# A change to a kernel

A Trainium2 kernel in raw Bass. Each change is traced through the code before it is run; then its result is given, and at the end why.

## The inputs

From the reference program:

~~~python
kernel_name = 'mk_vit_tower_d1_tok_img1024_r4_d0eb12'
~~~

The reference program's inputs, by name, type and shape:

~~~text
x: float32 [8, 3, 256, 256]
L0_tok_scharr: float32 [2, 1, 3, 3]
L0_attn_Wq: float32 [256, 256]
L0_attn_bq: float32 [256]
L0_attn_Wk: float32 [256, 256]
L0_attn_bk: float32 [256]
L0_attn_Wv: float32 [256, 256]
L0_attn_bv: float32 [256]
L0_attn_Wp: float32 [16, 16]
L0_ffn_ln_gamma: float32 [256]
L0_ffn_ln_beta: float32 [256]
L0_ffn_fc1_q: int32 [256, 1024]
L0_ffn_fc1_scales: float32 [2, 1024]
L0_ffn_fc1_bias: float32 [1024]
L0_ffn_fc2_q: int32 [1024, 256]
L0_ffn_fc2_scales: float32 [8, 256]
L0_ffn_fc2_bias: float32 [256]
~~~

## The kernel

This version passes the check below. Parts that the changes do not touch are left out, as marked.

~~~python
import concourse.bass as bass
from concourse import mybir
from contextlib import ExitStack
def vit_tower_kernel(nc, x, scharr, Wq, bq, Wk, bk, Wv, bv, Wp, ln_gamma, ln_beta,
                     fc1_q, fc1_scales, fc1_bias, fc2_q, fc2_scales, fc2_bias, out):
    fp32 = mybir.dt.float32
    fp32r = mybir.dt.float32r
    i32 = mybir.dt.int32
    ALU = mybir.AluOpType
    ACT = mybir.ActivationFunctionType
    AX = mybir.AxisListType
    P = 128
    B, C, N, E = x.shape
    NT = N // P
    KE = E // P
    D = Wp.shape[0]
    HEADS = E // D
    HPT = P // D
    F = fc1_q.shape[1]
    FT = F // P
    PAIRS = B // 2
    COLS = 2 * N
    EPS = 1e-5
    GRAY = (0.2989, 0.587, 0.114)
# ... lines 25 to 37 stand in the diff
    PBUF = 11
    OBUF = 6
    KB = 1024
    base = (nc.sbuf_base + 63) // 64 * 64
    def at(name, kb, shape, dt):
        size = 4
        for n in shape[1:]:
            size *= n
        assert base + int(kb * KB) + size <= nc.sbuf_usable_end, name
        return nc.alloc_sbuf_tensor_at(name, shape, dt, offset=base + int(kb * KB))
# ... lines 48 to 65 left out
    s_all = at("s_all", 18.25, [P, 18], fp32)
# ... lines 67 to 80 left out
    band_l = at("band_l", 84.75, [P, 3, 2, HALF], fp32r)
    halo_m = at("halo_m", 86.25, [HROWS, 3, 3], fp32)
    halo_p = at("halo_p", 86.3125, [HROWS, 2, 4, 3], fp32)
    halo_w = at("halo_w", 86.4375, [HROWS, 2, 4], fp32)
# ... lines 85 to 91 stand in the diff
    shift_a = at("shift_a", 86.9375, [P, 4], fp32)
    halo_b = at("halo_b", 97.25, [HROWS, NT, 2, P], fp32r)
    xt2_h = at("xt2_h", 89.25, [P, KE, COLS], fp32r)
    xt2_l = at("xt2_l", 93.25, [P, KE, COLS], fp32r)
    xn = at("xn", 99.25, [P, NT, 2, E], fp32)
    xt_h = at("xt_h", 103.25, [P, KE, COLS], fp32r)
    xt_l = at("xt_l", 107.25, [P, KE, COLS], fp32r)
# ... lines 99 to 101 left out
    wqk_l = at("wqk_l", 133.25, [P, KE, 3 * E], fp32r)
    bv2 = at("bv2", 139.25, [P, NT, E], fp32)
# ... lines 104 to 118 stand in the diff
    wp_rep = at("wp_rep", 172.5, [P, D], fp32)
    probs = at("probs", 43, [P, PBUF, NT * N], fp32)
# ... lines 121 to 134 left out
    osb = at("osb", 61, [P, 2, COLS], fp32)
    y_h = at("y_h", 143, [P, 2, FT, COLS], fp32r)
# ... lines 137 to 143 stand in the diff
    ctx = ExitStack()
    with ctx:
        def sem(name):
            return ctx.enter_context(nc.semaphore(name))
        bank = [ctx.enter_context(nc.psum_tensor(f"bank{r}", [P, COLS], fp32)) for r in range(8)]
# ... lines 149 to 152 left out
        s_halo_x = sem("halo_loaded")
        s_halo = [sem("halo_stacked0"), sem("halo_stacked1")]
# ... lines 155 to 163 left out
        s_zero = sem("zeroed")
        s_halom = sem("halo_mask_ready")
# ... lines 166 to 172 stand in the diff
        s_fold = sem("w_folded")
        s_wready = sem("qk_weights_ready")
        s_wvready = sem("v_weights_ready")
# ... lines 176 to 178 left out
        s_gray = sem("gray_summed")
        s_grayh = sem("gray_high_ready")
        s_glv = sem("gray_low_by_vector")
        s_glp = sem("gray_low_by_pool")
        s_edges = sem("edges_added")
        s_mv = sem("moments_ready")
        s_rstd = sem("rstd_ready")
        s_xn = sem("xn_ready")
# ... lines 187 to 213 left out
        s_f2 = sem("fc2_done")
# ... lines 215 to 238 stand in the diff
                r = (0, 1, 2, 3, 6, 7, 4, 5)[(n - fold_over) % 8]
            else:
                r = 4 + (n if n < fold_over else n - heads_begin) % 4
# ... lines 242 to 246 left out
        def wait_filled(eng, key):
            eng.wait_ge(s_fill[turn_at[key]], nth[key] + 1)
# ... lines 249 to 253 left out
        def filled(key):
# ... lines 255 to 261 stand in the diff
            b, i = s // UNITS, s % UNITS
            if i in (3, 7) and b + 1 < B:
# ... lines 264 to 294 left out
        ebank, before, held = {}, {}, {}
# ... lines 296 to 324 left out
        N3_READ = {n + 2: key for n, key in N3_MADE.items()}
# ... lines 326 to 341 stand in the diff
            def load_x(b):
                if b >= XBUF:
                    eng.wait_ge(s_gray, b - XBUF + 1)
                eng.dma_start(xr[:, b % XBUF], x[b].rearrange("c (t p) w -> p c t w", p=P)).then_inc(s_x[b % XBUF], 16)
            def store_qk(p, i):
                op, m = QKV[i]
                wait_read(eng, ("qkv", p, i))
                for part, src in enumerate((qk_h, qk_l)):
                    eng.dma_start(qk_dram[p, op, part, m * P:(m + 1) * P, :], src[:, i, :].bitcast(fp32)).then_inc(s_store[i], 16)
            def load_qk(p, m, k):
                r = p % 2
                op, slot, v = k // 6, k // 2 % 3, k % 2
                part = ((0, 1, 0), (0, 0, 1))[op][slot]
                dst = (qs, ks)[op]
                first = HALF * v + slot
                src = qk_dram[p, op, part, m * P:(m + 1) * P, :].rearrange("(u v d) t -> v d u t", v=2, d=D)[v]
# ... lines 358 to 361 left out
            def load_ffn(layer, part):
                q, sc, tiles = ((fc1_q, fc1_scales, KE), (fc2_q, fc2_scales, FT))[layer]
                lo, hi = (part % 2) * tiles // 2, (part % 2 + 1) * tiles // 2
                n = KE * F // tiles
                if part < 2:
                    src = q.rearrange("(k p) n -> p k n", p=P)[:, lo:hi]
                    eng.dma_start(wraw[:, lo * n:hi * n].rearrange("p (k n) -> p k n", k=hi - lo), src).then_inc(s_wraw, 16)
                else:
# ... lines 370 to 378 stand in the diff
            eng.dma_start(wp_rep[:], Wp.unsqueeze(0).broadcast_to([HPT, D, D])).then_inc(s_wpd, 16)
# ... lines 380 to 406 stand in the diff
                    load_qk(0, m, k)
            for i in range(4):
                store_qk(1, i)
            eng.wait_ge(s_glp, B - 2)
            eng.wait_ge(s_edges, NT * PAIRS)
            eng.wait_ge(s_wready, 4)
            eng.wait_ge(s_wvready, 1)
# ... lines 414 to 453 left out
        def _(eng):
            chain = [0]
            def link(ins):
# ... lines 457 to 475 stand in the diff
            for r in range(3):
                for q in (0, HALF):
                    half = masks[q:q + HALF, r]
                    eng.affine_select(out=half, in_=half, compare_op=ALU.not_equal, fill=1.0,
                                      base=1 - r, pattern=[[-1, HALF]], channel_multiplier=1).then_inc(s_masks, 1)
# ... lines 481 to 500 stand in the diff
                                   base=0, pattern=[[-D, HPT], [0, D]], channel_multiplier=1))
            eng.affine_select(out=diag, in_=diag, compare_op=ALU.is_ge, fill=0.0,
# ... lines 503 to 508 stand in the diff
                eng.wait_ge(s_grayh, b + 1)
                if p >= 2:
                    wait_filled(eng, ("tok", p - 2, 3))
                eng.tensor_tensor(gray_l[:, p % 2, :, b % 2, 1:E + 1], gray[:, b % 2],
                                  gray_h[:, p % 2, :, b % 2, 1:E + 1].bitcast(fp32), ALU.subtract).then_inc(s_glp, 1)
# ... lines 514 to 519 stand in the diff
                eng.tensor_tensor(shift_a[:, js], nmean_a[:, js], rstd[:, js], ALU.mult).then_inc(s_rstd, 1)
            def split_max(b, half):
                u = 2 * b + half
                wait_drained(eng, ("head", UNITS * b + 4 * half + 3, 1))
                if u >= 1:
                    wait_entry(eng, ("neg", (u - 1) // 2, (u - 1) % 2))
                src = negmax[:, b % 2, half * 4:(half + 1) * 4].rearrange("p u v t -> p v t u")
                hi, lo = ([negsplit[:, :, HALF * v + 4 * part:HALF * v + 4 * part + 4] for v in range(2)] for part in range(2))
# ... lines 528 to 591 left out
            def w2_step(i):
# ... lines 593 to 599 left out
                elif i in (1, 2):
                    h = slice((i - 1) * F // 2, i * F // 2)
                    link(eng.tensor_tensor(full[:, h], full[:, h], wscale[:, cols][:, h], ALU.mult))
                elif i == 3:
                    link(eng.tensor_scalar(w2h, full, 1.0, 0.0, ALU.mult, ALU.add))
# ... lines 605 to 633 stand in the diff
            for s in range(END):
                b = s // UNITS
                if s % UNITS == 1 and b + 1 < B:
# ... lines 637 to 662 left out
        def _(eng):
            chain = [0]
            def link(ins):
                chain[0] += 1
                ins.then_inc(s_dv, 1)
                eng.wait_ge(s_dv, chain[0])
            eng.memset(unused[:], 0.0).then_inc(s_cleared, 1)
            for c in (0, E - 1):
                eng.memset(halo[:].rearrange("p g t b e -> p (g t b) e")[:, :, c:c + 1].bitcast(fp32), 0.0).then_inc(s_border, 1)
            eng.memset(halo_b[:].bitcast(fp32), 0.0).then_inc(s_border, 1)
            for g in (gray_h, gray_l):
                for c in (0, E + 1):
# ... lines 675 to 690 stand in the diff
                                     op0=ALU.mult, op1=ALU.subtract).then_inc(s_band, 1)
            def gray_add(b):
                g = gray[:, b % 2]
                eng.wait_ge(s_gray0, b + 1)
                link(eng.scalar_tensor_tensor(out=g, in0=xr[:, b % XBUF, 1], scalar=GRAY[1], in1=g, op0=ALU.mult, op1=ALU.add))
                eng.scalar_tensor_tensor(out=g, in0=xr[:, b % XBUF, 2], scalar=GRAY[2], in1=g, op0=ALU.mult, op1=ALU.add).then_inc(s_gray, 1)
            def gray_low(b):
                p = b // 2
                eng.wait_ge(s_grayh, b + 1)
                eng.tensor_tensor(gray_l[:, p % 2, :, b % 2, 1:E + 1], gray[:, b % 2],
# ... lines 701 to 706 stand in the diff
                link(ins)
                link(eng.tensor_reduce(halo_w[:], halo_p[:], AX.X, ALU.add))
# ... lines 709 to 720 stand in the diff
                            dst = halo_b[:, t, half, HALF * k + col:HALF * k + col + 1]
                            eng.tensor_copy(dst, halo_ws[:, k, half:half + 1])
                for t in range(NT):
                    for k in range(2):
# ... lines 725 to 740 stand in the diff
            def weights(op):
                scale = Q_SCALE if op == 0 else 1.0
                eng.wait_ge(s_fold, op + 1)
                folded = bank[2 + op][:, :].rearrange("p (k n) -> p k n", k=KE)
                cols = slice(op * E, (op + 1) * E)
                link(eng.tensor_scalar(wqk_h[:, :, cols], folded, scale, None, ALU.mult))
                eng.scalar_tensor_tensor(out=wqk_l[:, :, cols], in0=folded, scalar=scale, in1=wqk_h[:, :, cols].bitcast(fp32),
                                         op0=ALU.mult, op1=ALU.subtract).then_inc(s_wready, 1)
                eng.wait_ge(s_fold, 3)
                eng.tensor_scalar(qk_bias[:, op], bank[0][:, KE * op:KE * (op + 1)], scale, None, ALU.mult).then_inc(s_wready, 1)
            def edges(p, t):
                wait_read(eng, ("tok", p, 2 * t))
                wait_read(eng, ("tok", p, 2 * t + 1))
                h = hid[:, p, t].rearrange("p b e -> p (b e)")
                eng.tensor_tensor(h, h, absd[:, t], ALU.add).then_inc(s_edges, 1)
            def moments(src, st, m, done, js=range(4)):
                for j in js:
                    ins = eng.bn_stats(st[:, j, :], src[:, j // 2, j % 2, :])
                link(ins)
                for j in js:
                    ins = eng.bn_aggr(m[:, j, :], st[:, j, :])
# ... lines 762 to 767 stand in the diff
                eng.wait_ge(s_hi, 6 * p + kf + 1)
                h, l = norms_of(p)
                eng.tensor_tensor(l[:, kf], turn_bank(key)[:, :], h[:, kf].bitcast(fp32), ALU.subtract).then_inc(freed(key), 1)
            def qkv_out(p, i):
                key = ("qkv", p, i)
                if QKV[i] is None:
                    b = 2 * p + i - 4
                    wait_filled(eng, key)
                    for t in range(NT):
                        dst = vals[:, b, t, 0:HEADS * VW].rearrange("p (h v) -> p h v", v=VW)[:, :, 0:D]
                        src = turn_bank(key)[:, t * E:(t + 1) * E].rearrange("p (h d) -> p h d", d=D)
# ... lines 779 to 787 left out
            def largest(k):
                b, u = k // UNITS, k % UNITS
                if b >= 2 and u % 4 == 0:
                    eng.wait_ge(s_split, 2 * (b - 2) + u // 4 + 1)
                for v in range(2):
                    key = ("head", k, v)
                    wait_entry(eng, key)
                    eng.tensor_reduce(negmax[:, b % 2, u, v], entry_bank(key)[:, :].rearrange("p (t k) -> p t k", t=NT),
                                      AX.X, ALU.max, negate=True).then_inc(s_done, 1)
# ... lines 797 to 822 left out
            def nt_parts(p, kf):
# ... lines 824 to 837 left out
                eng.tensor_tensor(nt_l[:, p % 2, kf], ntf[:, kf], nt_h[:, p % 2, kf].bitcast(fp32), ALU.subtract).then_inc(s_nt, 1)
            def y_low(n):
                p, f = n // FT, n % FT
                eng.wait_ge(s_silu, n + 1)
                eng.tensor_tensor(y_l[:, p % 2, f], yf[:, n % 2], y_h[:, p % 2, f].bitcast(fp32), ALU.subtract).then_inc(s_y, 1)
            def add_residual(p, j):
                h, b = j // 2, j % 2
                eng.wait_ge(s_f2, 4 * p + j + 1)
                eng.wait_ge(s_res, 4 * p + j + 1)
# ... lines 847 to 890 stand in the diff
                if s in (SLOTS - 1, SLOTS + 1):
                    copy_av((s - 3) // 2)
                if out_after(s):
                    if out_after(s)[0] == B - 1:
# ... lines 895 to 915 left out
        def _(eng):
            eng.wait_ge(s_cleared, 1)
            eng.activation(unused[:], unused[:], ACT.Copy)
            def gray_scale(b):
                eng.wait_ge(s_x[b % XBUF], 16 * (b // XBUF + 1))
                if 2 <= b < 4:
                    eng.wait_ge(s_glv, b - 1)
                elif b >= 4:
                    eng.wait_ge(s_glp, b - 3)
                eng.activation(gray[:, b % 2], xr[:, b % XBUF, 0], ACT.Copy, scale=GRAY[0]).then_inc(s_gray0, 1)
            def gray_high(b):
                p = b // 2
                eng.wait_ge(s_gray, b + 1)
# ... lines 929 to 934 stand in the diff
                    rows = slice(HALF * half, HALF * (half + 1))
                    wait_filled(eng, key)
                    eng.activation(hid[rows, p, t].rearrange("p b e -> p (b e)"), turn_bank(key)[0:HALF, :], ACT.Abs)
                    if p >= 1 and half == 0:
                        eng.wait_ge(s_edges, NT * (p - 1) + t + 1)
                    eng.activation(absd[rows, t], turn_bank(key)[HALF:P, :], ACT.Abs).then_inc(freed(key), 1)
            def tok_normalise(p, t):
                eng.wait_ge(s_rstd, NT * p + t + 1)
                if p >= 1 and t == 0:
                    wait_filled(eng, ("xt", p - 1, KE - 1))
                for j in (2 * t, 2 * t + 1):
                    ins = eng.activation(xn[:, j // 2, j % 2, :], hid[:, p, j // 2, j % 2, :], ACT.Identity, scale=rstd[:, j:j + 1],
                                         bias=shift_a[:, j:j + 1])
                ins.then_inc(s_xn, 1)
# ... lines 949 to 958 stand in the diff
                key = ("qkv", p, i)
# ... lines 960 to 963 left out
            def exp_head(n):
                eng.wait_ge(s_p2, n // 2 + 1)
                if n == 0:
                    eng.wait_ge(s_gray, B)
# ... lines 968 to 976 left out
            def copy_av(G):
                eng.wait_ge(s_av, G + 1)
                if G == 0:
                    wait_read(eng, ("qkv", PAIRS - 1, 5))
                eng.activation(otr_of(G), av[:, 0:N], ACT.Copy).then_inc(s_ot, 1)
            def silu(n):
                p, f = n // FT, n % FT
                src = bank[F1_BANKS[n % 3]][:, :]
# ... lines 985 to 987 left out
                eng.activation(y_h[:, p % 2, f], src, ACT.Silu, bias=b1col[:, f:f + 1])
# ... lines 989 to 1035 stand in the diff
                exp_head(2 * s + 1)
                if s % 2 == 1 and 3 <= s < SLOTS - 1:
# ... lines 1038 to 1045 left out
        def _(eng):
# ... lines 1047 to 1051 left out
            def tok(p, t):
                keys = [("tok", p, 2 * t + half) for half in range(2)]
                for key in keys:
                    wait_freed(eng, key)
                if t == 0:
                    if p == 0:
                        eng.wait_ge(s_glv, 2)
                    else:
                        eng.wait_ge(s_glp, 2 * p)
                dst = [turn_bank(key)[:, :].rearrange("p (b e) -> p b e", b=2) for key in keys]
                for dx in range(3):
                    for i, (w, g) in enumerate(((band_h, gray_h), (band_l, gray_h), (band_h, gray_l))):
                        for half in range(2):
# ... lines 1065 to 1078 stand in the diff
                               start=False, stop=True).then_inc(filled(key), 1)
            def keep_busy(n, dst):
                for i in range(n):
                    eng.transpose(dst[:, 0:P], ident[:], ident[:])
            def xt(p, kf):
                key = ("xt", p, kf)
                wait_freed(eng, key)
                if kf == 0:
                    eng.wait_ge(s_xn, NT * (p + 1))
                for b in range(2):
                    for t in range(NT):
                        c = (NT * b + t) * P
                        ins = eng.transpose(turn_bank(key)[:, c:c + P], xn[:, t, b, kf * P:(kf + 1) * P], ident[:])
                ins.then_inc(filled(key), 1)
# ... lines 1093 to 1210 left out
            def fc2(p, f, js=range(4)):
                eng.wait_ge(s_y, FT * p + f + 1)
                if f == 0 and p == 0:
                    eng.wait_ge(s_w2r, 4)
                    eng.wait_ge(s_exp, B * HEADS)
                    eng.wait_ge(s_ot, GROUPS)
                for j in js:
                    if f == 0 and p >= 1:
                        eng.wait_ge(s_osb, 4 * (p - 1) + j + 1)
                    rows = slice(j * P, (j + 1) * P)
                    ins = product(bank[4 + j][:, 0:E], [((y_h[:, p % 2, f, rows], y_l[:, p % 2, f, rows]), (w2_h[:, f], w2_l[:, f]))],
                                  more_after=f < FT - 1, first=f == 0)
# ... lines 1223 to 1230 stand in the diff
                tok(0, t)
            eng.wait_ge(s_wsrc, 32)
            for op in range(2):
                for m in range(KE):
# ... lines 1235 to 1253 left out
            def behind(*key):
                if key in NEG_AT:
# ... lines 1256 to 1279 stand in the diff
                if s % 2 == 0 and s + AHEAD < SLOTS:
# ... lines 1281 to 1314 left out
def kernel(**inputs):
# ... lines 1316 to 1321 left out
    for name in _INS:
        a = _np.ascontiguousarray(inputs[name])
        arrays[f"in_{name}"] = a
        args.append(nc.dram_tensor(f"in_{name}", a.shape, _mybir.dt.from_np(a.dtype), kind="ExternalInput").ap())
    args.append(nc.dram_tensor("out_0", (8, 256, 256), _mybir.dt.float32, kind="ExternalOutput").ap())
# ... lines 1327 to 1329 left out
~~~

## The check

Each version is built for the chip and then run in the instruction-level simulator with its race detector on. The run must end, and the outputs must be finite and agree with the reference within bounds. A version can fail by a data race, a semaphore race, a deadlock, NaN or inf, wrong values, a read of memory that it has not written, or a refusal by the build. The simulator fills memory that was never written with NaN and refuses most reads of bytes that still belong to an earlier tile.

## Change 1, to the kernel above

~~~diff
--- before.py
+++ after.py
@@ -25,13 +25,12 @@
     Q_SCALE = float(D) ** -0.5
     SPLIT = 3 * D
     HALF = P // 2
-    HROWS = 27
+    HROWS = 36
     NCOL = HALF + SPLIT
     UNITS = HEADS // 2
     VW = D + 1
     OROWS = 32
     SLOTS = B * UNITS
-    WARM = 18
     AHEAD = 10
     GROUPS = B * 4
     XBUF = 4
@@ -85,7 +84,6 @@
     halo_wh = at("halo_wh", 86.5, [HROWS, 2, 4], fp32r)
     halo_wl = at("halo_wl", 86.5625, [HROWS, 2, 4], fp32)
     halo_ws = at("halo_ws", 86.625, [HROWS, 2, 4], fp32)
-    second = at("second", 86.6875, [HROWS, 9], fp32)
     is_low = at("is_low", 86.75, [HROWS, 1], fp32)
     is_high = at("is_high", 86.8125, [HROWS, 1], fp32)
     nmean_a = at("nmean_a", 86.875, [P, 4], fp32)
@@ -104,15 +102,15 @@
     masks = at("masks", 141.25, [P, 3, HALF], fp32)
     qs = at("qs", 143, [P, 2, UNITS, COLS], fp32r)
     ks = at("ks", 175, [P, 2, UNITS, COLS], fp32r)
-    halo_x = at("halo_x", 143, [64, C, E], fp32)
-    halo_g = at("halo_g", 146, [64, E], fp32)
-    halo_h = at("halo_h", 147, [64, E], fp32r)
-    halo_l = at("halo_l", 148, [64, E], fp32r)
+    halo_x = at("halo_x", 143, [24, 2, C, E], fp32)
+    halo_g = at("halo_g", 149, [24, 2, E], fp32)
+    halo_hl = at("halo_hl", 173, [96, 2, E], fp32r)
     halo = at("halo", 191, [HROWS, 2, NT, 4, E], fp32r)
     wsrc = at("wsrc", 151, [P, 2, KE, E], fp32)
     wtr = at("wtr", 155, [P, 2, KE * E], fp32)
     gray = at("gray", 159, [P, 2, NT, E], fp32)
     absd = at("absd", 163, [P, NT, COLS], fp32)
+    band_t = at("band_t", 163, [P, 2, 3, 2, HALF], fp32)
     band = at("band", 167, [P, 3, 2, HALF], fp32)
     wv_src = at("wv_src", 170, [P, KE, E], fp32)
     wp_diag = at("wp_diag", 172, [P, P], fp32)
@@ -137,7 +135,7 @@
     y_l = at("y_l", 175, [P, 2, FT, COLS], fp32r)
     qk_dram = nc.dram_tensor("qk_parts", [PAIRS, 2, 2, E, COLS], fp32).ap()
     def norms_of(p):
-        return (xt2_h, xt2_l) if p == PAIRS - 1 else (xt_h, xt_l)
+        return (xt2_h, xt2_l) if p % 2 else (xt_h, xt_l)
     def otr_of(G):
         r = G % OBUF
         return otr_a[:, r] if r < 4 else otr_b[:, r - 4]
@@ -166,7 +164,11 @@
         s_border = sem("gray_borders_zeroed")
         s_pick = sem("pick_ready")
         s_band = sem("band_ready")
-        s_halo_g = sem("halo_split")
+        s_halo_z = sem("halo_parts_zeroed")
+        s_halo_0 = sem("halo_gray_begun")
+        s_halo_g = sem("halo_gray_ready")
+        s_halo_h = sem("halo_high_ready")
+        s_halo_l = sem("halo_low_ready")
         s_halo_b = sem("halo_bands_ready")
         s_wt = sem("w_transposed")
         s_wtc = sem("w_transpose_copied")
@@ -215,24 +217,18 @@
         s_osb = sem("out_rows_ready")
         s_out = [sem("out_stored0"), sem("out_stored1")]
         QKV = [(0, 0), (1, 0), (0, 1), (1, 1), None, None]
-        XT_LAST = (PAIRS - 2, 4)
-        turns = []
-        for p in range(-1, PAIRS):
-            if p + 1 < PAIRS:
-                turns.extend(("tok", p + 1, i) for i in range(2 if p >= 0 else 4))
-            if p >= 0:
-                if p + 1 < PAIRS:
-                    if p == 0:
-                        turns.extend(("tok", 1, i) for i in (2, 3))
-                    turns.extend(("xt", p, kf) for kf in range(KE))
-                for i in range(6):
-                    turns.append(("qkv", p, i))
-                    if i == 0 and 1 <= p < PAIRS - 1:
-                        turns.extend(("tok", p + 1, j) for j in (2, 3))
-                    if (p, i) == XT_LAST:
-                        turns.extend(("xt", p + 1, kf) for kf in range(KE))
+        TOK_AT = (1, 2)
+        XT_AT = 3
+        turns = [("tok", p, i) for p in range(2) for i in range(4)] + [("xt", 0, kf) for kf in range(KE)]
+        for p in range(PAIRS):
+            for i in range(6):
+                turns.append(("qkv", p, i))
+                if i in TOK_AT and p + 2 < PAIRS:
+                    turns.extend(("tok", p + 2, 2 * TOK_AT.index(i) + half) for half in range(2))
+                if i == XT_AT and p + 1 < PAIRS:
+                    turns.extend(("xt", p + 1, kf) for kf in range(KE))
         turn = {key: n for n, key in enumerate(turns)}
-        fold_over, heads_begin = turn["qkv", 0, 0], turn["tok", PAIRS - 1, 0]
+        fold_over, heads_begin = turn["qkv", 0, 0], turn["qkv", 1, 5]
         turn_at, nth, uses = {}, {}, [[] for r in range(8)]
         for n, key in enumerate(turns):
             if fold_over <= n < heads_begin:
@@ -255,7 +251,7 @@
             return s_fill[turn_at[key]]
         def freed(key):
             return s_free[turn_at[key]]
-        HEAD_AT = {("tok", 3, 1): 0, ("qkv", 2, 0): 1, ("tok", 3, 3): 2, ("qkv", 2, 2): 3, ("qkv", 2, 3): 4, ("qkv", 2, 5): 5,
+        HEAD_AT = {("qkv", 1, 5): 0, ("qkv", 2, 0): 1, ("qkv", 2, 1): 2, ("qkv", 2, 2): 3, ("qkv", 2, 3): 4, ("qkv", 2, 5): 5,
                    ("qkv", 3, 0): 6, ("qkv", 3, 1): 7, ("qkv", 3, 3): 8, ("qkv", 3, 4): 9}
         NEG_AT = {("qkv", 2, 5): 0, ("qkv", 3, 4): 1}
         def neg_after(s):
@@ -326,16 +322,15 @@
         def load_halo(eng, g):
             for r in range(3):
                 for t in range(NT):
-                    first = 32 * g + 4 * (NT * r + t)
+                    first = 4 * (NT * r + t)
                     row = (t * P + HALF - 1, t * P + HALF, P - t)[r]
-                    eng.dma_start(halo_x[first:first + 4], x[4 * g:4 * g + 4, :, row, :]).then_inc(s_halo_x, 16)
-        def stack_halo(eng, g, dx, parts=range(3)):
-            lo, hi = max(0, 1 - dx), E - max(0, dx - 1)
-            for part in parts:
-                src = (halo_h, halo_h, halo_l)[part]
-                first = 9 * part + dx
-                eng.dma_start(halo[first:first + 7:3, g, :, :, lo:hi].rearrange("r t b w -> r (t b) w").bitcast(fp32),
-                              src[32 * g:32 * g + 24, lo + dx - 1:hi + dx - 1].bitcast(fp32)).then_inc(s_halo[g], 16)
+                    eng.dma_start(halo_x[first:first + 4, g], x[4 * g:4 * g + 4, :, row, :]).then_inc(s_halo_x, 16)
+        def stack_halo(eng, g):
+            eng.wait_ge(s_halo_l, g + 1)
+            for dx in range(3):
+                lo, hi = max(0, 1 - dx), E - max(0, dx - 1)
+                eng.dma_start(halo[dx:dx + 34:3, g, :, :, lo:hi].rearrange("r t b w -> r (t b) w").bitcast(fp32),
+                              halo_hl[:, g, lo + dx - 1:hi + dx - 1].bitcast(fp32)).then_inc(s_halo[g], 16)
         block = ctx.enter_context(nc.Block())
         @block.sync
         def _(eng):
@@ -370,9 +365,7 @@
                     src = sc[lo:hi].rearrange("(a g) n -> a (g n)", a=1).broadcast_to([P, (hi - lo) * n])
                     eng.dma_start(wscale[:, lo * n:hi * n], src).then_inc(s_wraw, 16)
             eng.dma_start(s_all[:], scharr.rearrange("k o a b -> o (k a b)").broadcast_to([P, 18])).then_inc(s_scharr, 16)
-            load_x(0)
-            load_halo(eng, 0)
-            for b in range(1, 4):
+            for b in range(4):
                 load_x(b)
             eng.dma_start(wsrc[:, 0], Wq.rearrange("(k p) n -> p k n", p=P)).then_inc(s_wsrc, 16)
             eng.dma_start(wsrc[:, 1], Wk.rearrange("(k p) n -> p k n", p=P)).then_inc(s_wsrc, 16)
@@ -380,27 +373,24 @@
             for i, src in enumerate((bq, bk)):
                 eng.dma_start(qk_bcol[:, i, :], src.rearrange("(m p) -> p m", p=P), allow_slow_non_contiguous=True).then_inc(s_wpd, 16)
             eng.wait_ge(s_border, 7)
-            eng.wait_ge(s_halo_g, 1)
-            stack_halo(eng, 0, 2)
-            stack_halo(eng, 0, 1, (2,))
+            stack_halo(eng, 0)
             load_halo(eng, 1)
+            load_x(4)
             eng.dma_start(wv_src[:], Wv.rearrange("(k p) n -> p k n", p=P)).then_inc(s_wld, 16)
+            load_x(5)
             for t in range(NT):
                 eng.dma_start(bv2[:, t, :], bv.rearrange("(a n) -> a n", a=1).broadcast_to([P, E])).then_inc(s_wld, 16)
+            for b in range(6, B):
+                load_x(b)
             for dst, src in ((gamma, ln_gamma), (beta, ln_beta), (b1col, fc1_bias)):
                 eng.dma_start(dst[:], src.rearrange("(m p) -> p m", p=P), allow_slow_non_contiguous=True).then_inc(s_small, 16)
             eng.dma_start(b2[:], fc2_bias.rearrange("(a n) -> a n", a=1).broadcast_to([P, E])).then_inc(s_small, 16)
-            for b in range(4, B):
-                load_x(b)
-                if b == 5:
-                    eng.wait_ge(s_halo_g, 2)
-                    for dx in range(3):
-                        stack_halo(eng, 1, dx)
+            stack_halo(eng, 1)
             for i in range(4):
                 store_qk(0, i)
             eng.wait_ge(s_fold, 3)
             for g in range(2):
-                eng.wait_ge(s_halo[g], 16 * 9)
+                eng.wait_ge(s_halo[g], 16 * 3)
             for m in range(KE):
                 stored(0, m)
                 for k in range(12):
@@ -457,19 +447,6 @@
                 chain[0] += 1
                 ins.then_inc(s_pl, 1)
                 eng.wait_ge(s_pl, chain[0])
-            def halo_split(g):
-                rows = slice(32 * g, 32 * g + 24)
-                eng.wait_ge(s_halo_x, 16 * 6 * (g + 1))
-                if g == 1:
-                    eng.wait_ge(s_glp, 2)
-                eng.tensor_scalar(halo_g[rows], halo_x[rows, 0], GRAY[0], 0.0, ALU.mult, ALU.add)
-                for c in (1, 2):
-                    ins = eng.tensor_scalar(halo_x[rows, c], halo_x[rows, c], GRAY[c], 0.0, ALU.mult, ALU.add)
-                link(ins)
-                for c in (1, 2):
-                    link(eng.tensor_tensor(halo_g[rows], halo_g[rows], halo_x[rows, c], ALU.add))
-                link(eng.tensor_scalar(halo_h[rows], halo_g[rows], 1.0, 0.0, ALU.mult, ALU.add))
-                eng.tensor_tensor(halo_l[rows], halo_g[rows], halo_h[rows].bitcast(fp32), ALU.subtract).then_inc(s_halo_g, 1)
             eng.memset(ident[:], 0.0).then_inc(s_zero, 1)
             eng.memset(masks[:], 0.0).then_inc(s_zero, 1)
             eng.wait_ge(s_zero, 2)
@@ -481,20 +458,23 @@
             eng.wait_ge(s_masks, 6)
             eng.affine_select(out=ident[:], in_=ident[:], compare_op=ALU.not_equal, fill=1.0,
                               base=0, pattern=[[-1, P]], channel_multiplier=1).then_inc(s_ident, 1)
-            eng.memset(second[:], 0.0).then_inc(s_halom, 1)
+            eng.memset(halo_hl[:].bitcast(fp32), 0.0).then_inc(s_halo_z, 1)
             eng.memset(halo_m[:], 0.0).then_inc(s_halom, 1)
+            eng.memset(is_low[:], 1.0).then_inc(s_halom, 1)
             eng.wait_ge(s_halom, 2)
-            eng.affine_select(out=second[:], in_=second[:], compare_op=ALU.not_equal, fill=1.0,
-                              base=-9, pattern=[[-1, 9]], channel_multiplier=1).then_inc(s_halom, 1)
             for part in range(3):
                 eng.affine_select(out=halo_m[:], in_=halo_m[:], compare_op=ALU.not_equal, fill=1.0,
-                                  base=-9 * part, pattern=[[-3, 3], [-1, 3]], channel_multiplier=1).then_inc(s_halom, 1)
-                eng.wait_ge(s_halom, 4 + part)
+                                  base=-12 * part, pattern=[[-3, 3], [-1, 3]], channel_multiplier=1).then_inc(s_halom, 1)
+                eng.wait_ge(s_halom, 3 + part)
+            link(eng.affine_select(out=is_low[:], in_=is_low[:], compare_op=ALU.is_ge, fill=0.0,
+                                   base=-12, pattern=[[0, 1]], channel_multiplier=1))
+            link(eng.affine_select(out=is_low[:], in_=is_low[:], compare_op=ALU.is_ge, fill=0.0,
+                                   base=23, pattern=[[0, 1]], channel_multiplier=-1))
+            eng.tensor_scalar(is_high[:], is_low[:], -1.0, 1.0, ALU.mult, ALU.add).then_inc(s_halom, 1)
             link(eng.memset(mhalf[:], -0.5))
             link(eng.memset(negsplit[:], 0.0))
             eng.memset(vals[:, :, :, 0:HEADS * VW].rearrange("p b t (h v) -> p (b t) h v", v=VW)[:, :, :, D:VW], 1.0).then_inc(s_zero, 1)
             eng.memset(vals[:].rearrange("p b t n -> p (b t) n")[:, :, HEADS * VW:], 0.0).then_inc(s_zero, 1)
-            halo_split(0)
             eng.wait_ge(s_wpd, 48)
             diag = wp_diag[:].rearrange("p (h e) -> p h e", e=D)
             link(eng.affine_select(out=diag, in_=wp_rep[:].unsqueeze(1).broadcast_to([P, HPT, D]), compare_op=ALU.is_ge, fill=0.0,
@@ -503,6 +483,8 @@
                               base=D - 1, pattern=[[D, HPT], [0, D]], channel_multiplier=-1).then_inc(s_diag, 1)
             def gray_high(b):
                 eng.wait_ge(s_gray, b + 1)
+                if b >= 4:
+                    wait_filled(eng, ("tok", b // 2 - 2, 3))
                 eng.tensor_scalar(gray_h[:, (b // 2) % 2, :, b % 2, 1:E + 1], gray[:, b % 2], 1.0, 0.0, ALU.mult, ALU.add).then_inc(s_grayh, 1)
             def gray_low(b):
                 p = b // 2
@@ -514,6 +496,8 @@
             def tok_rstd(p, t):
                 js = slice(2 * t, 2 * t + 2)
                 eng.wait_ge(s_mv, NT * p + t + 1)
+                if p >= 1:
+                    eng.wait_ge(s_xn, NT * (p - 1) + t + 1)
                 eng.tensor_scalar(nmean_a[:, js], mv[:, js, 0], -1.0, 0.0, ALU.mult, ALU.add)
                 link(eng.tensor_scalar(vareps[:, js], mv[:, js, 1], EPS, 1.0, ALU.add, ALU.mult))
                 link(eng.tensor_tensor(rstd[:, js], vareps[:, js], mhalf[:, js], ALU.pow))
@@ -605,29 +589,25 @@
                 else:
                     h = slice((i - 4) * F // 2, (i - 3) * F // 2)
                     eng.tensor_tensor(w2l[:, h], full[:, h], w2h[:, h].bitcast(fp32), ALU.subtract).then_inc(s_w2r, 1)
-            gray_high(2)
-            gray_low(2)
-            gray_high(3)
-            gray_low(3)
+            for b in range(2, 4):
+                gray_high(b)
+                gray_low(b)
             eng.wait_ge(s_wld, 16 * (NT + 1))
             link(eng.tensor_scalar(wqk_h[:, :, 2 * E:], wv_src[:], 1.0, 0.0, ALU.mult, ALU.add))
             eng.tensor_tensor(wqk_l[:, :, 2 * E:], wv_src[:], wqk_h[:, :, 2 * E:].bitcast(fp32), ALU.subtract).then_inc(s_wvready, 1)
-            tok_rstd(0, 0)
-            tok_rstd(0, 1)
-            eng.wait_ge(s_wvready, 1)
-            eng.wait_ge(s_rstd, 2)
-            halo_split(1)
-            eng.wait_ge(s_halo_g, 2)
-            tok_rstd(1, 0)
-            tok_rstd(1, 1)
-            gray_low(4)
-            gray_low(5)
-            tok_rstd(2, 0)
-            tok_rstd(2, 1)
-            gray_low(6)
-            gray_low(7)
-            tok_rstd(3, 0)
-            tok_rstd(3, 1)
+            for t in range(NT):
+                tok_rstd(0, t)
+            for b in range(4, 6):
+                gray_high(b)
+                gray_low(b)
+            for t in range(NT):
+                tok_rstd(1, t)
+            for t in range(NT):
+                tok_rstd(2, t)
+                gray_high(6 + t)
+                gray_low(6 + t)
+            for t in range(NT):
+                tok_rstd(3, t)
             split_max(0, 0)
             split_max(0, 1)
             spare = [s for s in range(6, SLOTS - 8) if s % 8 in (0, 2, 3, 4, 6, 7)]
@@ -675,16 +655,15 @@
                     eng.memset(g[:].rearrange("p a t b e -> p (a t b) e")[:, :, c:c + 1].bitcast(fp32), 0.0).then_inc(s_border, 1)
             eng.wait_ge(s_scharr, 16)
             eng.wait_ge(s_masks, 6)
+            taps = s_all[:].rearrange("p (k a d) -> p a d k", k=2, a=3)
+            shape = [P, 3, 2, HALF]
+            by_row = (band[:], band_t[:, 0], band_t[:, 1])
             for dy in range(3):
-                for k in range(2):
-                    for dx in range(3):
-                        w = s_all[:, 9 * k + 3 * dy + dx:9 * k + 3 * dy + dx + 1]
-                        if dy == 0:
-                            ins = eng.tensor_scalar(band[:, dx, k], masks[:, dy], w, None, ALU.mult)
-                        else:
-                            ins = eng.scalar_tensor_tensor(out=band[:, dx, k], in0=masks[:, dy], scalar=w,
-                                                           in1=band[:, dx, k], op0=ALU.mult, op1=ALU.add)
-                link(ins)
+                ins = eng.tensor_tensor(by_row[dy], masks[:, dy].unsqueeze(1).unsqueeze(1).broadcast_to(shape),
+                                        taps[:, dy].unsqueeze(3).broadcast_to(shape), ALU.mult)
+            link(ins)
+            for dy in (1, 2):
+                link(eng.tensor_tensor(band[:], band[:], by_row[dy], ALU.add))
             flat = [t[:].rearrange("p d k j -> p (d k j)") for t in (band, band_h, band_l)]
             link(eng.tensor_scalar(flat[1], flat[0], 0.5, None, ALU.mult))
             eng.scalar_tensor_tensor(out=flat[2], in0=flat[0], scalar=0.5, in1=flat[1].bitcast(fp32),
@@ -701,6 +680,7 @@
                                   gray_h[:, p % 2, :, b % 2, 1:E + 1].bitcast(fp32), ALU.subtract).then_inc(s_glv, 1)
             def halo_bands():
                 eng.wait_ge(s_halom, 6)
+                eng.wait_ge(s_border, 3)
                 for i, (r, dy) in enumerate(((1, 2), (0, 0), (2, 2), (2, 0))):
                     ins = eng.tensor_tensor(halo_p[:, :, i], halo_m[:, r].unsqueeze(1).broadcast_to([HROWS, 2, 3]),
                                             s_all[0:HROWS].rearrange("p (k a) -> p k a", k=2)[:, :, 3 * dy:3 * dy + 3], ALU.mult)
@@ -709,12 +689,9 @@
                 link(eng.tensor_scalar(halo_wh[:], halo_w[:], 0.5, None, ALU.mult))
                 link(eng.scalar_tensor_tensor(out=halo_wl[:], in0=halo_w[:], scalar=0.5, in1=halo_wh[:].bitcast(fp32),
                                               op0=ALU.mult, op1=ALU.subtract))
-                link(eng.tensor_reduce(is_low[:], second[:], AX.X, ALU.add))
-                link(eng.tensor_scalar(is_high[:], is_low[:], -1.0, 1.0, ALU.mult, ALU.add))
                 link(eng.tensor_scalar(halo_wl[:], halo_wl[:], is_low[:, 0:1], None, ALU.mult))
                 link(eng.scalar_tensor_tensor(out=halo_ws[:], in0=halo_wh[:].bitcast(fp32), scalar=is_high[:, 0:1],
                                               in1=halo_wl[:], op0=ALU.mult, op1=ALU.add))
-                eng.wait_ge(s_border, 3)
                 for half, col in enumerate((HALF - 1, 0)):
                     for k in range(2):
                         for t in range(NT):
@@ -725,16 +702,26 @@
                         col = HALF * k + (HALF - 1) * (1 - t)
                         ins = eng.tensor_copy(halo_b[:, t, 1 - t, col:col + 1], halo_ws[:, k, 2 + t:3 + t])
                 ins.then_inc(s_halo_b, 1)
+            def halo_add(g):
+                eng.wait_ge(s_halo_0, g + 1)
+                link(eng.scalar_tensor_tensor(out=halo_g[:, g], in0=halo_x[:, g, 1], scalar=GRAY[1], in1=halo_g[:, g], op0=ALU.mult, op1=ALU.add))
+                eng.scalar_tensor_tensor(out=halo_g[:, g], in0=halo_x[:, g, 2], scalar=GRAY[2], in1=halo_g[:, g],
+                                         op0=ALU.mult, op1=ALU.add).then_inc(s_halo_g, 1)
+            def halo_low(g):
+                eng.wait_ge(s_halo_h, g + 1)
+                eng.tensor_tensor(halo_hl[64:88, g], halo_g[:, g], halo_hl[0:24, g].bitcast(fp32), ALU.subtract).then_inc(s_halo_l, 1)
             gray_add(0)
+            halo_add(0)
             gray_low(0)
             gray_add(1)
+            halo_low(0)
             gray_low(1)
             halo_bands()
             gray_add(2)
+            gray_add(3)
             for op in range(2):
                 eng.wait_ge(s_wt, op + 1)
                 eng.tensor_copy(wtr[:, op], bank[op][:, :]).then_inc(s_wtc, 1)
-            gray_add(3)
             eng.wait_ge(s_ident, 1)
             link(eng.tensor_reduce(picked[:], ident[:].rearrange("p (v c r u) -> p u v c r", v=2, c=8, r=2)[:, :, :, 0], AX.XY, ALU.add))
             eng.tensor_copy(pick[:], picked[:]).then_inc(s_pick, 1)
@@ -762,6 +749,8 @@
                 ins.then_inc(done, 1)
             def tok_moments(p, t):
                 eng.wait_ge(s_edges, NT * p + t + 1)
+                if p >= 1:
+                    eng.wait_ge(s_rstd, NT * (p - 1) + t + 1)
                 moments(hid[:, p], stats, mv, s_mv, (2 * t, 2 * t + 1))
             def xt_low(p, kf):
                 key = ("xt", p, kf)
@@ -847,44 +836,36 @@
                 if p >= 1 and b == 0:
                     eng.wait_ge(s_out[h], 32 * p)
                 eng.tensor_tensor(osb[:, h, b * E:(b + 1) * E], bank[4 + j][:, 0:E], hid[:, p, h, b, :], ALU.add).then_inc(s_osb, 1)
-            edges(0, 0)
-            tok_moments(0, 0)
-            edges(0, 1)
-            tok_moments(0, 1)
+            def tok_stats(p, t):
+                edges(p, t)
+                tok_moments(p, t)
+            tok_stats(0, 0)
+            halo_add(1)
+            tok_stats(0, 1)
             for op in range(2):
                 weights(op)
+            halo_low(1)
+            gray_add(4)
+            for kf in range(KE):
+                xt_low(0, kf)
+            gray_add(5)
+            tok_stats(1, 0)
             for p in range(PAIRS):
-                more = p + 1 < PAIRS
-                if more:
-                    edges(p + 1, 0)
-                if more:
-                    if p == 0:
-                        tok_moments(1, 0)
-                        edges(1, 1)
-                        tok_moments(1, 1)
-                    for kf in range(KE):
-                        xt_low(p, kf)
-                    for i in range(2):
-                        if ("tok", p + 1, i) in HEAD_AT:
-                            largest(HEAD_AT["tok", p + 1, i])
-                    if p:
-                        tok_moments(p + 1, 0)
-                    if p + 2 < PAIRS:
-                        gray_add(2 * p + 4)
                 for i in range(6):
                     qkv_out(p, i)
-                    if i == 0 and p + 2 < PAIRS:
-                        gray_add(2 * p + 5)
                     if ("qkv", p, i) in HEAD_AT:
                         largest(HEAD_AT["qkv", p, i])
-                    if i == 0 and more and p:
-                        edges(p + 1, 1)
-                        tok_moments(p + 1, 1)
-                        if ("tok", p + 1, 3) in HEAD_AT:
-                            largest(HEAD_AT["tok", p + 1, 3])
-                    if (p, i) == XT_LAST:
+                    if (p, i) == (0, 0):
+                        tok_stats(1, 1)
+                    if i in TOK_AT and p + 2 < PAIRS:
+                        if p == 0 and i == TOK_AT[1]:
+                            gray_add(6)
+                        tok_stats(p + 2, TOK_AT.index(i))
+                    if i == XT_AT and p + 1 < PAIRS:
                         for kf in range(KE):
                             xt_low(p + 1, kf)
+                        if p == 0:
+                            gray_add(7)
             for s in range(END):
                 if s + AHEAD < SLOTS:
                     largest(s + AHEAD)
@@ -929,6 +910,14 @@
                 if p >= 2:
                     wait_filled(eng, ("tok", p - 2, 3))
                 eng.activation(gray_h[:, p % 2, :, b % 2, 1:E + 1], gray[:, b % 2], ACT.Copy).then_inc(s_grayh, 1)
+            def halo_scale(g):
+                eng.wait_ge(s_halo_x, 16 * 6 * (g + 1))
+                eng.activation(halo_g[:, g], halo_x[:, g, 0], ACT.Copy, scale=GRAY[0]).then_inc(s_halo_0, 1)
+            def halo_high(g):
+                eng.wait_ge(s_halo_z, 1)
+                eng.wait_ge(s_halo_g, g + 1)
+                eng.activation(halo_hl[32:56, g], halo_g[:, g], ACT.Copy)
+                eng.activation(halo_hl[0:24, g], halo_g[:, g], ACT.Copy).then_inc(s_halo_h, 1)
             def edge(p, t):
                 for half in range(2):
                     key = ("tok", p, 2 * t + half)
@@ -949,10 +938,8 @@
             def xt_high(p, kf):
                 key = ("xt", p, kf)
                 wait_filled(eng, key)
-                if p == PAIRS - 1:
-                    wait_filled(eng, ("tok", p, 3))
-                elif p >= 1:
-                    wait_filled(eng, ("qkv", p - 1, 5))
+                if p >= 2:
+                    wait_filled(eng, ("qkv", p - 2, 5))
                 eng.activation(norms_of(p)[0][:, kf], turn_bank(key)[:, :], ACT.Copy).then_inc(s_hi, 1)
             def qk_high(p, i):
                 op, m = QKV[i]
@@ -989,47 +976,45 @@
                 if n >= 2:
                     eng.wait_ge(s_y, n - 1)
                 eng.activation(yf[:, n % 2], src, ACT.Silu, bias=b1col[:, f:f + 1]).then_inc(s_silu, 1)
+            load_halo(eng, 0)
             gray_scale(0)
             gray_high(0)
+            halo_scale(0)
             gray_scale(1)
+            halo_high(0)
             gray_high(1)
-            eng.wait_ge(s_border, 7)
-            eng.wait_ge(s_halo_g, 1)
-            stack_halo(eng, 0, 0)
-            stack_halo(eng, 0, 1, (0, 1))
             gray_scale(2)
             gray_scale(3)
             for t in range(NT):
                 edge(0, t)
+            gray_scale(4)
+            halo_scale(1)
             tok_normalise(0, 0)
+            halo_high(1)
             edge(1, 0)
             tok_normalise(0, 1)
+            eng.wait_ge(s_wready, 4)
+            for kf in range(KE):
+                xt_high(0, kf)
+            gray_scale(5)
             edge(1, 1)
             for p in range(PAIRS):
-                more = p + 1 < PAIRS
-                if more and p:
-                    edge(p + 1, 0)
-                for kf in range(KE):
-                    xt_high(p, kf)
-                if p + 2 < PAIRS:
-                    gray_scale(2 * p + 4)
-                if p == 0:
-                    eng.wait_ge(s_wready, 4)
                 if p == PAIRS - 1:
                     neg_rows(0, 0)
                 for i in range(4):
                     qk_high(p, i)
-                    if i == 0 and more and p:
-                        edge(p + 1, 1)
-                    if i == 0 and p + 2 < PAIRS:
-                        gray_high(2 * p + 4)
-                        gray_scale(2 * p + 5)
-                    if i == 1 and more:
-                        tok_normalise(p + 1, 0)
-                    if i == 1 and p + 2 < PAIRS:
-                        gray_high(2 * p + 5)
-                if more:
-                    tok_normalise(p + 1, 1)
+                    if i == 1 and p + 1 < PAIRS:
+                        for t in range(NT):
+                            tok_normalise(p + 1, t)
+                    if i in TOK_AT and p + 2 < PAIRS:
+                        edge(p + 2, TOK_AT.index(i))
+                        if p == 0 and i == TOK_AT[0]:
+                            gray_scale(6)
+                    if i == XT_AT and p + 1 < PAIRS:
+                        for kf in range(KE):
+                            xt_high(p + 1, kf)
+                        if p == 0:
+                            gray_scale(7)
             neg_rows(0, 1)
             for s in range(SLOTS):
                 exp_head(2 * s)
@@ -1065,14 +1050,13 @@
                             rows = slice(HALF * half, HALF * (half + 1))
                             eng.matmul(dst[half], w[rows, dx].rearrange("p k j -> p (k j)"), g[rows, p % 2, t, :, dx:dx + E],
                                        start=dx == 0 and i == 0, stop=False)
-                if p == 0:
-                    return
-                tok_halo(p, t)
+                if p >= 1:
+                    tok_halo(p, t)
             def tok_halo(p, t):
                 if p == 0 and t == 0:
                     eng.wait_ge(s_halo_b, 1)
                 if p % 2 == 0 and t == 0:
-                    eng.wait_ge(s_halo[p // 2], 16 * 9)
+                    eng.wait_ge(s_halo[p // 2], 16 * 3)
                 for half in range(2):
                     key = ("tok", p, 2 * t + half)
                     eng.matmul(turn_bank(key)[:, :].rearrange("p (b e) -> p b e", b=2), halo_b[:, t, half], halo[:, p // 2, t, 2 * (p % 2):2 * (p % 2) + 2],
@@ -1223,8 +1207,9 @@
                     if f == FT - 1:
                         ins.then_inc(s_f2, 1)
             eng.wait_ge(s_ident, 1)
-            eng.wait_ge(s_gray, 1)
-            keep_busy(WARM, bank[0])
+            keep_busy(44, bank[0])
+            eng.wait_ge(s_gray, 2)
+            keep_busy(8, bank[0])
             eng.wait_ge(s_band, 1)
             eng.wait_ge(s_border, 7)
             for t in range(NT):
@@ -1256,24 +1241,18 @@
                     neg(0, NEG_AT[key])
                 if key in HEAD_AT:
                     scores_by_query(HEAD_AT[key])
+            for t in range(NT):
+                tok(1, t)
+            for kf in range(KE):
+                xt(0, kf)
+            eng.wait_ge(s_wready, 4)
             for p in range(PAIRS):
-                more = p + 1 < PAIRS
-                if more:
-                    tok(p + 1, 0)
-                    behind("tok", p + 1, 1)
-                    if p == 0:
-                        tok(1, 1)
-                    for kf in range(KE):
-                        xt(p, kf)
-                if p == 0:
-                    eng.wait_ge(s_wready, 4)
                 for i in range(6):
                     qkv(p, i)
                     behind("qkv", p, i)
-                    if i == 0 and more and p:
-                        tok(p + 1, 1)
-                        behind("tok", p + 1, 3)
-                    if (p, i) == XT_LAST:
+                    if i in TOK_AT and p + 2 < PAIRS:
+                        tok(p + 2, TOK_AT.index(i))
+                    if i == XT_AT and p + 1 < PAIRS:
                         for kf in range(KE):
                             xt(p + 1, kf)
             for s in range(END):
~~~

### Trace

1. Hunks in order.
- `HROWS` 27→36, `WARM` removed; `second` removed.
- `halo_x` [24,2,C,E] at 143, `halo_g` at 149, new `halo_hl` [96,2,E] at 173, new `band_t` at 163.
- `norms_of` alternates on `p % 2`.
- New semaphores `s_halo_z/0/h/l`; `s_halo_g` renamed.
- `turns`, `heads_begin`, `HEAD_AT` reordered.
- `load_halo`, `stack_halo` rewritten; `s_halo` counts 16*9→16*3.
- Sync: loads reordered.
- Pool: `halo_split` removed, masks rebuilt, waits added, all `gray_high` for b≥2.
- Vector: band build, `halo_add`, `halo_low`, new order.
- Scalar: `load_halo(eng, 0)`, `halo_scale`, `halo_high`, new order.
- PE: warm-up, new order.

2. Space. N=E=256, NT=KE=2, PAIRS=4, C=3. `halo_x` is 2·3·256·4 = 6 KiB, 143–149. `halo_g` is 149–151, ending at `wsrc`. `halo_hl` is 173–175, after `wp_rep` (172.5 plus D·4 bytes) and ending at `ks`. `band_t` is 2·3·2·64·4 = 3 KiB, 163–166, inside `absd` (163–167). `HROWS` changes partitions only. `halo` keeps its bytes.

3. `band_t` against `absd`. Vector reads `band_t` under `link`, before `s_band`. PE waits `s_band` before `tok(0, t)`, and `edge` writes `absd` after `wait_filled`. That chain orders them. The three broadcast products are four-dimensional, and only the last is linked; they write three different regions.

4. `s_halo_x` when written and waited. Scalar issues six DMAs (`load_halo(eng, 0)`), 16 each. `halo_scale(0)` waits 96. Could group 1's increments help meet 96? Sync issues `load_halo(eng, 1)` after `stack_halo(eng, 0)`, which waits `s_halo_l ≥ 1`. That comes from `halo_low(0)` ← `s_halo_h` ← `halo_high(0)` ← `s_halo_g` ← `halo_add(0)` ← `s_halo_0` ← `halo_scale(0)`, past the wait on 96. So only group 0 can reach 96, and 192 needs all twelve. The semaphore is now raised from two HWDGE queues, in ordered phases.

5. Halo layout. The source `halo_hl[:, g]` has 96 partitions; the destination `dx:dx+34:3` has 12 rows × 8 (t,b). Row j takes source partitions 8j..8j+7. j=0–2 is high (0:24), j=3 zero, j=4–6 high (32:56), j=7 zero, j=8–10 low (64:88), j=11 zero. Halo row = 3j+dx = 12·part+3r+dx, which matches `base=-12 * part, pattern=[[-3, 3], [-1, 3]]`. The highest row is 2+33=35 < 36. For part 0, rows 0–8 are selected and rows 9–11 get weight 0. `is_low` keeps rows with p−12 ≥ 0 and 23−p ≥ 0, i.e. 12..23, the middle part, as `second` picked 9..17 before. Zero rows come from the Pool memset, waited through `s_halo_z` in `halo_high`. Border columns are zeroed under `s_border`, and sync waits 7 before stacking.

6. `s_halom`: two memsets give 2, three selects give 3, 4, 5 (each waited), `is_high` gives 6. `halo_bands` waits 6. The two `is_low` selects are linked.

7. `halo_high`: two activations, with the increment on the second. The PSUM page of the Trainium skill states ScalarE's queue is strict FIFO, so `s_halo_h` covers both. `halo_low` reads `halo_g` and `halo_hl[0:24]`, both starting at partition 0, and writes from partition 64; the inputs share a quadrant. Starts 0, 32, 64 are all quadrant starts.

8. Gray pipeline. `s_grayh` is raised by scalar for b=0,1 and by Pool for b≥2. Pool `gray_high(2)` waits `s_gray ≥ 3`, after vector's `gray_low(1)` passed `s_grayh ≥ 2`, so counts stay in order. Pool's `gray_high(b≥4)` overwrites slot p%2 after `wait_filled(("tok", b//2−2, 3))`. `gray_scale(4)` waits `s_glp ≥ 1`, `gray_scale(7)` waits 4, each the low of b−2.

9. Turns: 0–7 tok 0 and 1, 8–9 xt 0, 10 qkv(0,0) = `fold_over`, 11, tok2 12–13, 14, tok2 15–16, 17 qkv(0,3), xt1 18–19, 20–21, then p=1: 22, 23, tok3 24–25, 26, tok3 27–28, 29, xt2 30–31, 32, 33 = `heads_begin`. Turns 0–9 use banks 4+n%4. Turns 10–32 use (0,1,2,3,6,7,4,5): turn 32 has index 22%8=6, bank 4; turn 33 restarts at bank 4 and waits for it to be freed. Heads start after qkv(1,5); banks 0–3 last held turns 26–29, freed before scalar and vector advance, but the `ebank` lines are left out.

10. Deadlock, prologue. Sync: `stack_halo(0)` needs only the early chain. `load_x(4)` waits `s_gray ≥ 1`, `load_x(7)` waits 4; vector's `gray_add(3)` needs `gray_scale(3)`, needing `s_glv ≥ 2`. `stack_halo(1)` needs `halo_low(1)`, after `weights`, which needs PE's fold. Scalar `halo_high(1)` follows `tok_normalise(0, 0)`, needing Pool `tok_rstd(0,0)` ← `tok_stats(0,0)`; `halo_add(1)` follows that and needs `halo_scale(1)`, issued earlier on scalar. `edge(1, 0)` needs PE `tok(1,0)`, needing `s_glp ≥ 2`. PE `xt(0,0)` (turn 8, bank 4) waits for `edge(1,0)` and `s_xn ≥ 2`. `xt(0,1)` (bank 5) also comes from `edge(1,0)`. `absd[:,0]` in `edge(1,0)` waits `s_edges ≥ 1`. Scalar's `s_wready ≥ 4` comes from `weights`, before `xt_low(0)`. No cycle appears.

11. Deadlock, p=0. Vector `gray_add(5)` needs `gray_scale(5)` (after `xt_high(0)`), then `tok_stats(1,0)`. Pool runs highs/lows 4, 5 (tok 0 filled), then `tok_rstd(1,·)`. Scalar at i=1 normalises pair 1, needing `tok_stats(1,1)` after `qkv_out(0,0)`; available. `tok(2,0)` needs `s_glp ≥ 4` and `s_halo[1]`; sync reaches `stack_halo(1)` after `load_x(7)`. `edge(2,0)` waits `s_edges ≥ 3`. `gray_scale(6)` then `gray_add(6)`, Pool `gray_high(6)` after `tok_rstd(2,0)`. Pool `tok_rstd(2,1)` waits `s_xn ≥ 4`, then `gray_high(7)` waits `s_gray ≥ 8`: `gray_add(7)` follows `xt_low(1)`, `gray_scale(7)` follows `xt_high(1)`. `tok(3,0)` at (1,1) needs `s_glp ≥ 6`, reached by then.

12. Moments reuse. `mv` of pair p+1 is written after `s_rstd ≥ NT·(p−1)+t+1`; `rstd` and `shift_a` are rewritten after `s_xn` for the previous pair. tok_rstd(3,0) waits `s_xn ≥ 5`, scalar at (1,1); `tok_stats(3,0)` waits `s_rstd ≥ 5`. Both new waits close the overwrite. `xn` waits xt(p−1) filled.

13. Aliases. `xt2_h/l` (89.25–97.25) is now written from p=1; previously a wait on tok(3,3) guarded it. `halo_b` starts at 97.25, outside. What else lies at 87–97 is in left-out lines; the removed wait `wait_filled(eng, ("tok", p, 3))` hints at an alias. `xt_high(1)` runs at (0,3), before tok(3) reads. Printed buffers read by tok: `band_l` 84.75–86.25, `halo_b`, `halo` 191. `gray_h/gray_l` addresses are left out. The diff renames nothing there, so no overlap is shown. `qs` overwrites `halo_x/g/hl` after waits on `s_halo` of 48 each, full counts. `qs` also covers `gray` and `absd`; the first loads precede the `s_glp` wait, and which part they fill is left out.

14. Forecast. No printed line gives a certain fault. The riskiest access is the early write of `xt2_h` for p=1 without the tok(3,3) wait; for p=3 it is closed by `wait_filled(eng, ("qkv", p - 2, 5))`, and for p=1 the printed addresses show no overlap. A data race there is the main possibility; a pass is expected.

Verdict before the run: it passes the check (chance of passing: 57 in 100).

### Result

The version failed with a data race.

~~~text
PsumBankConflict: PSUM bank conflict (core 0): PE WRITE(bank5) and the earlier PE WRITE(bank5) both use PSUM bank 5, partitions 0-31, and nothing orders them: the earlier instruction is PE instruction #70 and engine PE is only synchronized with PE instructions through #0. PSUM collision: two Tensor Engine matmuls from different row tiles (stationary operands at SBUF partitions 64 and 0, tiling mode 64x128) write the same PSUM bank quadrant (partitions 0-127 and 0-127) without ordering. The PE array runs different row tiles of one tiling mode concurrently; on trn2 this is NRT error 1004 (PSUM_COLLISION) at 4 or more fp32 columns per matmul and silently wrong sums at 1-2 columns.
Prior Instruction I-2684 :  PE Matmult out=[dt.float32@bank5_set:[[512, 128], [1, 512]]] in=[dt.float32r@gray_l_80_set+132098:[[2064, 64], [258, 2], [1, 256]], dt.float32r@band_h_81_set+24832:[[384, 64], [1, 128]]] start_tensor_calc=False stop_tensor_calc=False tile_size=(64, 128) tile_position=(64, 0) 
Current Instruction I-2715 :  PE Matmult out=[dt.float32@bank5_set:[[512, 128], [1, 512]]] in=[dt.float32r@halo_110_set:[[4096, 36], [1, 512]], dt.float32r@halo_b_93_set+128:[[512, 36], [1, 128]]] start_tensor_calc=False stop_tensor_calc=True tile_size=(64, 128) tile_position=(0, 0)  update:S[filled5]++1
~~~

## Trying a fix

The message names two unordered PE writes to bank 5. The prior one multiplies `gray_l` by `band_h` with 64 rows at tile_position (64, 0). The current one multiplies `halo` by `halo_b` with 36 rows at (0, 0); `halo_b` offset 128 is t=0, half=1. Bank 5 is turn 1, ("tok", 0, 1). With 52 `keep_busy` transposes and 18 matmuls in `tok(0, 0)`, PE instruction #70 is its last upper-half matmul. `HROWS` 27→36 set it off: 27 rows likely ran in a 32-row tile mode, while 36 need 64 rows, the band's own mode, whose row tiles run concurrently. Every `tok_halo(p, t)` with half 1 has the slip; half 0 shares row tile 0. A repair must complete the upper band product first. A counted wait in `tok_halo` covers all pairs and keeps the 36-row stack and its three DMAs.

~~~diff
--- before.py
+++ after.py
@@ -161,4 +161,5 @@
         s_diag = sem("wp_diagonal_ready")
         s_zero = sem("zeroed")
+        s_upper = sem("upper_band_done")
         s_halom = sem("halo_mask_ready")
         s_border = sem("gray_borders_zeroed")
@@ -1049,6 +1050,7 @@
                         for half in range(2):
                             rows = slice(HALF * half, HALF * (half + 1))
-                            eng.matmul(dst[half], w[rows, dx].rearrange("p k j -> p (k j)"), g[rows, p % 2, t, :, dx:dx + E],
-                                       start=dx == 0 and i == 0, stop=False)
+                            ins = eng.matmul(dst[half], w[rows, dx].rearrange("p k j -> p (k j)"), g[rows, p % 2, t, :, dx:dx + E],
+                                             start=dx == 0 and i == 0, stop=False)
+                ins.then_inc(s_upper, 1)
                 if p >= 1:
                     tok_halo(p, t)
@@ -1060,4 +1062,6 @@
                 for half in range(2):
                     key = ("tok", p, 2 * t + half)
+                    if half == 1:
+                        eng.wait_ge(s_upper, NT * p + t + 1)
                     eng.matmul(turn_bank(key)[:, :].rearrange("p (b e) -> p b e", b=2), halo_b[:, t, half], halo[:, p // 2, t, 2 * (p % 2):2 * (p % 2) + 2],
                                start=False, stop=True).then_inc(filled(key), 1)
~~~

Each `tok(p, t)` raises `s_upper` once, on its last half-1 matmul, and calls run in order, so `NT * p + t + 1` names exactly that matmul. PE waits only on its own earlier work, so no cycle arises, and a later increment follows the counted ones on the same engine. One more semaphore is used. The chief risk is a second fault hidden behind this early stop, in the reordered turns or the earlier `xt2_h` writes. Chance of passing: 66 in 100.

The patched version passed the check.

The pass confirms that the wait on `s_upper` orders the two row tiles' writes, and at every pair, since each `tok_halo` runs it before its `half` 1 matmul; the patched version was not run on a chip. The patch cures the fault. It gives up the overlap of that matmul, and of what PE issues behind it, with the upper band matmuls, and keeps the 36 rows. The try's "must" is too strict: the wait is one repair, and a layout that keeps the two products out of different row tiles of one mode would be another. That 27 rows used a 32-row mode stays a guess, marked likely. That no cycle arises leans on left-out lines, which call `tok_halo` for pair 0.

## Why change 1 failed

The rule that decides the case comes from the message and the Trainium skill's PSUM page: different row tiles of one tiling mode must not write one bank quadrant unordered. Queue order on PE does not supply that order. Before the change no wait protected these lines; likely only the different tile mode of 27 rows did.

A chip could be harmed if the two writes overlap in time (not run): the page gives error 1004 at 4 or more columns, and these write 512. The likeliest collision is at p ≥ 1, where `tok_halo` follows the band matmuls and only its `half` 0 matmul stands between the two writes.

The trace in hindsight. Step 2 dismissed the constant with "`HROWS` changes partitions only." It assumed that a partition count matters only for space. Those partitions are the contraction rows of the `tok_halo` matmul, and 27→36 crosses 32.

No step visited that matmul. Step 5 checked the contents of the 36 rows and step 9 checked bank turns. Neither set `halo_b[:, t, half]` (start partition 0) against `w[rows, dx]` (start 64 for `half` 1), though both are printed and both write `turn_bank(key)` with no PE wait on the band matmuls. Step 14's "No printed line gives a certain fault" is therefore false.

Step 12 misnames one index: the wait `s_rstd ≥ NT·(p−1)+t+1` in `tok_moments(p, t)` guards the `mv` of pair p, not of pair p+1; this has no part in the fault. The early `xt2_h` write suspected in steps 13 and 14 stands unchanged in the patched version, and the check raised nothing there; that settles nothing about the chip.

To carry over. When a change alters the partition count of a matmul operand across 32 or 64, work out its new tile size and position. Then list the other matmuls into the same PSUM bank quadrant: where one has the same tiling mode and a different row tile, queue order is not enough, and the two need an order such as a semaphore wait gives, separate banks or quadrants, or a layout that keeps them out of different row tiles of one mode.
